# A change to a kernel

A Trainium2 kernel in Tile for eight cores. Each change is traced through the code before it is run; then its result is given, and at the end why.

## The inputs

From the reference program:

~~~python
kernel_name = 'mk_vit_tower_cls_d1_tok_img768_r4_b27b77'
~~~

The reference program's inputs, by name, type and shape, before any split over the cores:

~~~text
x: bfloat16 [64, 3, 224, 224]
cls_tok: bfloat16 [1, 1, 192]
L0_tok_W_proj: bfloat16 [192, 768]
L0_tok_b_proj: bfloat16 [192]
L0_attn_wq: bfloat16 [4, 192, 192]
L0_attn_wk: bfloat16 [4, 192, 192]
L0_attn_wv: bfloat16 [4, 192, 192]
L0_attn_wo: bfloat16 [4, 192, 192]
L0_attn_w_gate: bfloat16 [192, 768]
L0_attn_w_up: bfloat16 [192, 768]
L0_ffn_gate_w: bfloat16 [192, 4]
L0_ffn_gate_b: bfloat16 [4]
L0_ffn_gate_center: bfloat16 [4]
L0_ffn_w1: bfloat16 [4, 192, 768]
L0_ffn_b1: bfloat16 [4, 768]
L0_ffn_w2: bfloat16 [4, 768, 192]
L0_ffn_b2: bfloat16 [4, 192]
~~~

## The kernel

This version passes the check below.

~~~python
import numpy as np
import ml_dtypes
import concourse.bass as bass
from concourse import mybir
BF = mybir.dt.bfloat16
FH = mybir.dt.float16
F32 = mybir.dt.float32
AF = mybir.ActivationFunctionType
AL = mybir.AluOpType
AX = mybir.AxisListType
NB = 7
WID = [96, 96, 96, 96, 70, 38, 6]
WQ = [95, 95, 95, 95, 69, 37, 5]
LIM = 92416.0
OFF = [0, 96, 192, 288, 384, 454, 492]
PW = 498
S = 197
NTOK = 8 * S
def input_shard_spec():
    return {"x": (("core_a", "core_b", "hbm"), None, None, None)}
def _consts():
    bf = ml_dtypes.bfloat16
    ident = np.eye(128, dtype=bf)
    mask = np.zeros((128, PW), dtype=np.float32)
    for p in range(128):
        for j in range(NB):
            for r in range(WID[j]):
                k, q = 32 * j + p % 32, 32 * j + r
                if k < S and q < S and 0 <= q - k < 64:
                    mask[p, OFF[j] + r] = 1
    hm = np.zeros((128, 4), dtype=np.float32)
    for p in range(128):
        hm[p, (p // 16) % 4] = 1
    od = np.zeros((128, 3, 32), dtype=np.float32)
    for p in range(128):
        for v in range(3):
            for c in range(32):
                if c % 4 == p // 32 and (c % 16 // 4 == v or c % 16 >= 12):
                    od[p, v, c] = 1
    ex = np.zeros((128, 6, 2, 64), dtype=np.float32)
    for i in range(6):
        for g in range(2):
            for c in range(64):
                for lo in (0, 16):
                    ex[32 * (2 * (i % 2) + g) + lo + 4 * (i // 2) + c // 16, i, g, c] = 1
    lom = np.where(np.arange(128) % 32 >= 16, -1.0, 0.0).astype(np.float32)[:, None]
    p_, c_ = np.arange(128), np.arange(32)
    osum = (p_[:, None] // 16 == c_[None, :] % 8).astype(bf)
    hm8 = (p_[:, None] // 16 == np.arange(8)[None, :]).astype(np.float32)
    qi = 128 * np.arange(2)[None, :, None] + p_[:, None, None]
    dk = qi - np.arange(S)[None, None, :]
    mq = np.where((dk >= 0) & (dk < 64), 0.0, -1e30).astype(np.float32)
    return ident, mask.astype(bf), hm, od.astype(bf), ex.astype(bf), osum, hm8, mq, lom, np.zeros((1, 3 * 3136), dtype=bf)
def kernel(tc, ins, outs):
    nc = tc.nc
    out = outs[0]
    ident_d, mask_d, hm_d, od_d, ex_d, os_d, hm8_d, mq_d, lom_d, z_d = [nc.inline_tensor(a, name=f"cst{i}") for i, a in enumerate(_consts())]
    PSUM = bass.MemoryType.PSUM
    NT = [128] * 12 + [40]
    TS = [128, S - 128]
    COL = [128 * t for t in range(11)] + [1448, 1408]
    CH = [0, 384, 768, 1152, 1448, 1576]
    with tc.tile_pool(name="per", bufs=1) as per:
        identb = per.tile([128, 128], BF, name="identb")
        ident = per.tile([128, 128], FH, name="ident")
        identf = per.tile([128, 128], F32, name="identf")
        nc.sync.dma_start(out=identb[:], in_=ident_d[:, :])
        nc.vector.tensor_copy(ident[:], identb[:])
        nc.vector.tensor_copy(identf[:], identb[:])
        h = per.tile([128, 13, 192], BF, name="h")
        h2 = per.tile([128, 13, 192], F32, name="h2")
        x2T = per.tile([96, 2, NTOK], FH, name="x2T")
        eq = per.tile([128, 13, 4], F32, name="eq")
        nhalf = per.tile([128, 1], F32, name="nhalf")
        nc.vector.memset(nhalf[:], -0.5)
        CTILES = [[0, 1, 2], [3, 4, 5], [6, 7, 8], [9, 12, 10], [11]]
        PIECES = [[0, 1, 2], [3, 4, 5], [6], [7], [8], [9, 12], [10], [11]]
        PC = {t: (z, k) for z, tl in enumerate(PIECES) for k, t in enumerate(tl)}
        ys = []
        def layernorm(sp, items):
            st = sp.tile([128, 2, 6], F32, name="st", bufs=3)
            mv = sp.tile([128, 2, 2], F32, name="mv", bufs=3)
            ve = sp.tile([128, 2], F32, name="ve", bufs=3)
            rs = sp.tile([128, 2], F32, name="rs", bufs=3)
            for k, (src, dst, n) in enumerate(items):
                nc.vector.bn_stats(st[:n, k], src)
                nc.vector.bn_aggr(mv[:n, k], st[:n, k])
                nc.vector.tensor_scalar(ve[:n, k : k + 1], mv[:n, k, 1:2], 1e-5, None, AL.add)
                nc.gpsimd.tensor_tensor(rs[:n, k : k + 1], ve[:n, k : k + 1], nhalf[:n, :], AL.pow)
            for k, (src, dst, n) in enumerate(items):
                nc.vector.tensor_scalar(dst, src, mv[:n, k, 0:1], rs[:n, k : k + 1], AL.subtract, AL.mult)
        with tc.tile_pool(name="at", bufs=1) as at, \
                tc.tile_pool(name="ps_s", bufs=2, space=PSUM) as ps_s, \
                tc.tile_pool(name="ps_o", bufs=1, space=PSUM) as ps_o, \
                tc.tile_pool(name="ps_w", bufs=4, space=PSUM) as ps_w:
            wkc = tc.tile_pool(name="wk", bufs=2)
            wk = wkc.__enter__()
            wp = at.tile([96, 2, 768], BF, name="wp", tag="wp")
            nc.sync.dma_start(out=wp[:], in_=ins["L0_tok_W_proj"][:, :].rearrange("(m p) k -> p m k", p=96))
            X = at.tile([128, 4, 14, 224], BF, name="X", tag="X")
            x = ins["x"]
            raw = {}
            def load_x(b4, eng=nc.sync):
                for c in range(3):
                    for hf in range(2):
                        eng.dma_start(out=X[64 * hf + 16 * c : 64 * hf + 16 * c + 16, b4],
                                          in_=x[4 * hf + b4, c].rearrange("(hp ph) w -> ph hp w", ph=16))
            def load_w(eng, nm):
                if nm in ("w_gate", "w_up"):
                    raw[nm] = at.tile([96, 2, 768], BF, name="r" + nm, tag="r" + nm)
                    eng.dma_start(out=raw[nm][:], in_=ins["L0_attn_" + nm][:, :].rearrange("(m p) k -> p m k", p=96))
                else:
                    raw[nm] = at.tile([96, 8, 192], BF, name="r" + nm, tag="r" + nm)
                    eng.dma_start(out=raw[nm][:], in_=ins["L0_attn_" + nm][:, :, :].rearrange("e (m p) c -> p (e m) c", p=96))
            def cst(nm, shape, dt, src, eng=nc.gpsimd):
                t_ = at.tile(shape, dt, name=nm)
                eng.dma_start(out=t_[:], in_=src)
                return t_
            load_x(0, nc.sync)
            load_x(1, nc.sync)
            for b0, b1_ in ((0, 1), (1, 4)):
                for hf in range(2):
                    nc.gpsimd.dma_start(out=X[64 * hf + 48 : 64 * hf + 64, b0:b1_].rearrange("p b a w -> p (b a w)"),
                                        in_=z_d[:, 0 : (b1_ - b0) * 3136].to_broadcast([16, (b1_ - b0) * 3136]))
            bp = cst("bp", [96, 2], BF, ins["L0_tok_b_proj"][:].rearrange("(m p) -> p m", p=96))
            cls = cst("cls", [96, 2], BF, ins["cls_tok"][0, 0].rearrange("(m p) -> p m", p=96))
            load_w(nc.sync, "wk")
            load_w(nc.sync, "wq")
            load_w(nc.sync, "wv")
            load_w(nc.sync, "wo")
            load_w(nc.sync, "w_gate")
            load_w(nc.sync, "w_up")
            hm = cst("hm", [128, 4], F32, hm_d[:, :])
            osum = cst("osum", [128, 32], BF, os_d[:, :])
            mask = cst("mask", [128, PW], BF, mask_d[:, :])
            od = cst("od", [128, 3, 32], BF, od_d[:, :, :], nc.sync)
            ex = cst("ex", [128, 6, 2, 64], BF, ex_d[:, :, :, :], nc.sync)
            lom = cst("lom", [128, 1], F32, lom_d[:, :], nc.sync)
            gw = cst("gw", [96, 2, 4], BF, ins["L0_ffn_gate_w"][:, :].rearrange("(k p) e -> p k e", p=96), nc.sync)
            gb = at.tile([128, 8], BF, name="gb")
            nc.sync.dma_start(out=gb[:, 0:4], in_=ins["L0_ffn_gate_b"][:].unsqueeze(0).to_broadcast([128, 4]))
            nc.sync.dma_start(out=gb[:, 4:8], in_=ins["L0_ffn_gate_center"][:].unsqueeze(0).to_broadcast([128, 4]))
            gbc = at.tile([128, 4], F32, name="gbc")
            nc.vector.tensor_tensor(gbc[:], gb[:, 0:4], gb[:, 4:8], AL.subtract)
            b2 = at.tile([128, 4, 192], BF, name="b2")
            nc.sync.dma_start(out=b2[:].rearrange("p e c -> p (e c)"), in_=ins["L0_ffn_b2"][:, :].rearrange("e c -> (e c)").unsqueeze(0).to_broadcast([128, 768]))
            b1 = at.tile([128, 24], BF, name="b1")
            for e in range(4):
                nc.sync.dma_start(out=b1[:, 6 * e : 6 * e + 6], in_=ins["L0_ffn_b1"][e].rearrange("(m p) -> p m", p=128))
            one96 = at.tile([96, 128], BF, name="one96")
            nc.vector.memset(one96[:], 1.0)
            scl = at.tile([128, 8], F32, name="scl")
            hTl = at.tile([96, 2, 40], F32, name="hTl")
            oTl = at.tile([128, 6, 40], FH, name="oTl")
            W1, W2 = [], []
            def load_ffn():
                for e, (t1, t2) in enumerate(zip(("rwq", "rwk", "rwv", "rwo"), ("rw_gate", "rw_up", "wp", "wguT"))):
                    W1.append(at.tile([96, 2, 768], BF, name=f"w1_{e}", tag=t1))
                    nc.sync.dma_start(out=W1[e][:], in_=ins["L0_ffn_w1"][e].rearrange("(k p) n -> p k n", p=96))
                    W2.append(at.tile([128, 6, 192], BF, name=f"w2_{e}", tag=t2))
                    nc.sync.dma_start(out=W2[e][:], in_=ins["L0_ffn_w2"][e].rearrange("(m p) n -> p m n", p=128))
            fill = at.tile([128, 512], BF, name="fill")
            nc.vector.memset(fill[:], 0.0)
            warm = ps_s.tile([128, 512], F32, name="Sp")
            for _ in range(12):
                nc.tensor.matmul(warm[:], fill[:, 0:128], fill[:], start=True, stop=True)
            Wt = at.tile([128, 16, 192], BF, name="Wt", tag="Wt")
            nc.vector.memset(Wt[:], 0.0)
            for m in range(2):
                for q in range(2):
                    pt = ps_w.tile([128, 8, 96], BF, name="pt", tag="w")
                    for pw in range(8):
                        nc.tensor.transpose(pt[0:48, pw, :], wp[:, m, (8 * q + pw) :: 16], identb[0:96, 0:96])
                    nc.vector.tensor_copy(Wt[0:48, 8 * q : 8 * q + 8, 96 * m : 96 * m + 96], pt[0:48])
                    nc.scalar.copy(Wt[64:112, 8 * q : 8 * q + 8, 96 * m : 96 * m + 96], pt[0:48])
            WT = {}
            def prep_w(nm):
                WT[nm] = at.tile([128, 2, 768], BF, name="T" + nm)
                nc.gpsimd.memset(WT[nm][96:128], 0.0)
                for kk in range(2):
                    pt = ps_w.tile([128, 8, 96], BF, name="pt", tag="w")
                    for em in range(8):
                        nc.tensor.transpose(pt[0:96, em, :], raw[nm][:, em, 96 * kk : 96 * kk + 96], identb[0:96, 0:96])
                    nc.scalar.copy(WT[nm][0:96, kk, :], pt[0:96].rearrange("p a b -> p (a b)"))
            G = at.tile([128, 6, 384], FH, name="G")
            def prep_g():
                wguT = at.tile([96, 8, 384], BF, name="wguT", tag="wguT")
                for gi, nm in enumerate(("w_gate", "w_up")):
                    for m in range(2):
                        pt = ps_w.tile([128, 8, 96], BF, name="pt", tag="w")
                        for ek in range(8):
                            nc.tensor.transpose(pt[0:96, ek, :], raw[nm][:, m, 96 * ek : 96 * ek + 96], identb[0:96, 0:96])
                        nc.vector.tensor_copy(wguT[:, :, gi * 192 + m * 96 : gi * 192 + m * 96 + 96], pt[0:96])
                for i in range(6):
                    pg = ps_w.tile([128, 384], F32, name="pg", tag="w")
                    for hf in range(2):
                        gx = 2 * i + hf
                        e, gg = gx // 3, gx % 3
                        for kk in range(2):
                            nc.tensor.matmul(pg[64 * hf : 64 * hf + 64, :], raw["wo"][:, e * 2 + kk, gg * 64 : gg * 64 + 64],
                                             wguT[:, e * 2 + kk, :], start=kk == 0, stop=kk == 1)
                    nc.vector.tensor_copy(G[:, i, 0:192], pg[:, 0:192])
                    nc.vector.tensor_scalar(G[:, i, 192:384], pg[:, 192:384], 0.5, None, AL.mult)
            xT = at.tile([128, 2, 8, 224], FH, name="xT")
            nc.gpsimd.memset(xT[0:96, :, :, S:224], 0.0)
            nc.gpsimd.memset(xT[96:128], 0.0)
            vbds = []
            for z in range(2):
                v_ = at.tile([128, NB, 12, 64], FH, name=f"vbd{z}", tag=f"vbd{z}")
                vbds.append(v_)
            def tok_steps(p):
                pss = []
                d = {}
                def mm(m):
                    if m == 0:
                        pss.extend(ps_w.tile([96, 2, 196], F32, name="pk", tag="w") for _ in range(2))
                    for pw in range(16):
                        for hf in range(2):
                            nc.tensor.matmul(
                                pss[hf][:, m, :].rearrange("p (a b) -> p a b", b=14),
                                Wt[64 * hf : 64 * hf + 64, pw, 96 * m : 96 * m + 96],
                                X[64 * hf : 64 * hf + 64, p].rearrange("p hp (wp pw) -> p hp wp pw", pw=16)[:, :, :, pw],
                                start=pw == 0, stop=pw == 15)
                def ev():
                    d["hT"] = hT = wk.tile([96, 2, 2, S], F32, name="hT", bufs=1)
                    for hf in range(2):
                        nc.vector.tensor_copy(hT[:, :, hf, 0], cls[:])
                        for m in range(2):
                            nc.scalar.activation(hT[:, m, hf, 1:S], pss[hf][:, m, :], AF.Identity, bias=bp[:, m : m + 1])
                    nc.gpsimd.tensor_copy(hTl[:, :, 10 * p : 10 * p + 10], hT[:, :, 1, S - 10 : S])
                def ln(k2):
                    hT = d["hT"][:].rearrange("p m a s -> p m (a s)")
                    ns = [128, 128] if k2 == 0 else [128, 10]
                    pt = ps_w.tile([128, 2, 192], F32, name="pt2", tag="w")
                    for z in range(2):
                        k = 2 * k2 + z
                        for m in range(2):
                            nc.tensor.transpose(pt[: ns[z], z, 96 * m : 96 * m + 96], hT[:, m, 128 * k : 128 * k + ns[z]], identf[0:96, 0:96])
                    nz = 2 - k2
                    nc.scalar.copy(h[:, 3 * p + 2 * k2 : 3 * p + 2 * k2 + nz, :], pt[:, 0:nz, :])
                    if k2 == 0:
                        d["xh"] = wk.tile([128, 4, 192], FH, name="xh", bufs=3)
                    layernorm(wk, [(pt[: ns[z], z, :], d["xh"][: ns[z], 2 * k2 + z, :], ns[z]) for z in range(2)])
                def tr():
                    px = ps_w.tile([96, 2, 2 * S], FH, name="px", tag="w")
                    for k in range(4):
                        n = 128 if k < 3 else 10
                        for m in range(2):
                            nc.tensor.transpose(px[:, m, 128 * k : 128 * k + n], d["xh"][:n, k, 96 * m : 96 * m + 96], ident[:n, :n])
                    nc.vector.tensor_copy(xT[0:96, :, 2 * p : 2 * p + 2, 0:S], px[:].rearrange("p m (a s) -> p m a s", s=S))
                def hl():
                    pt = ps_w.tile([128, 192], F32, name="pt2", tag="w")
                    for m in range(2):
                        nc.tensor.transpose(pt[:40, 96 * m : 96 * m + 96], hTl[:, m, :], identf[0:96, 0:96])
                    nc.scalar.copy(h[:40, 12, :], pt[:40])
                L = [lambda: mm(0), lambda: mm(1), ev, lambda: ln(0), lambda: ln(1), tr]
                if p == 3:
                    L.append(hl)
                return L
            st8 = {}
            def prep_steps(s):
                d = st8[s] = {}
                d["vbd"] = vbds[s % 2]
                L = []
                def qk(nm, i2):
                    if nm not in d:
                        d[nm] = wk.tile([128, 6, 224 if nm == "wk" else 198], FH, name="t" + nm)
                        if nm == "wk":
                            nc.vector.memset(d[nm][:, :, 198:224], 0.0)
                    pq = ps_w.tile([128, 2, 198], F32, name="pq", tag="w")
                    for z in range(2):
                        for kk in range(2):
                            nc.tensor.matmul(pq[:, z, :], WT[nm][:, kk, 128 * (2 * i2 + z) : 128 * (2 * i2 + z) + 128], xT[:, kk, s, 0:198],
                                             start=kk == 0, stop=kk == 1)
                    if nm == "wk" and i2 == 1:
                        nc.vector.tensor_copy(d[nm][:, 2 * i2 : 2 * i2 + 2, 0:198], pq[:])
                    else:
                        nc.scalar.copy(d[nm][:, 2 * i2 : 2 * i2 + 2, 0:198], pq[:])
                def kb():
                    d["kbd"] = kbd = wk.tile([128, 6 * NB, 4, 32], FH, name="kbd")
                    for hh in range(4):
                        nc.vector.tensor_scalar(kbd[:, :, hh, :], d["wk"][:].rearrange("p i (j k) -> p (i j) k", k=32), hm[:, hh : hh + 1], None, AL.mult)
                def vv(j2):
                    if "vs" not in d:
                        d["vs"] = wk.tile([128, NB, 12, 16], FH, name="vs", bufs=1)
                    nj = min(2, NB - 2 * j2)
                    pv = ps_w.tile([128, 2, 192], F32, name="pv", tag="w")
                    for jz in range(nj):
                        j = 2 * j2 + jz
                        for kk in range(2):
                            for hh in range(4):
                                nc.tensor.matmul(pv[32 * hh : 32 * hh + 32, jz, :].rearrange("p (g d) -> p g d", d=16), xT[:, kk, s, 32 * j : 32 * j + 32],
                                                 WT["wv"][:, kk, :].rearrange("p (g h d) -> p g h d", h=4, d=16)[:, :, hh, :],
                                                 start=kk == 0, stop=kk == 1, tile_position=(0, 32 * hh), skip_group_check=True)
                    nc.scalar.copy(d["vs"][:, 2 * j2 : 2 * j2 + nj].rearrange("p a g d -> p a (g d)"), pv[:, 0:nj, :])
                def vb():
                    for hh in range(4):
                        nc.gpsimd.tensor_copy(d["vbd"][32 * hh : 32 * hh + 32, :, :, 16 * hh : 16 * hh + 16].rearrange("p a g d -> p (a g) d"),
                                              d["vs"][32 * hh : 32 * hh + 32].rearrange("p a g d -> p (a g) d"))
                def sq(nm):
                    d["s" + nm] = sq_ = wk.tile([128, 6, 198], BF, name="sq", bufs=1)
                    nc.vector.tensor_tensor(sq_[:], d[nm][:, :, 0:198], d[nm][:, :, 0:198], AL.mult)
                def norm(nm):
                    pn = ps_w.tile([96, 2, 198], F32, name="pn", tag="w")
                    for i2 in range(3):
                        nc.tensor.matmul(pn[32 * i2 : 32 * i2 + 32, :, :], osum[:], d["s" + nm][:, 2 * i2 : 2 * i2 + 2, :], start=True, stop=True,
                                         tile_position=(0, 32 * i2), skip_group_check=True)
                    d["m" + nm] = mx_ = wk.tile([96, 2], F32, name="nm_" + nm)
                    nc.vector.tensor_reduce(mx_[:], pn[:], AX.X, AL.max)
                def flag():
                    pf = wk.tile([96, 2], F32, name="pf")
                    nc.vector.tensor_tensor(pf[:], d["mwk"][:], d["mwq"][:], AL.mult)
                    fb = wk.tile([96, 2], BF, name="fb")
                    nc.vector.tensor_scalar(fb[:], pf[:], LIM, None, AL.is_ge)
                    pc = ps_w.tile([128, 2], F32, name="pc", tag="w")
                    nc.tensor.matmul(pc[:], one96[:], fb[:], start=True, stop=True)
                    cn = wk.tile([128, 1], F32, name="cn")
                    nc.vector.tensor_reduce(cn[:], pc[:], AX.X, AL.add)
                    nc.vector.tensor_scalar(scl[:, s : s + 1], cn[:], 0.5, 0.25, AL.is_lt, AL.mult)
                for i2 in range(3):
                    L.append(lambda i2=i2: qk("wk", i2))
                L.append(kb)
                L.append(lambda: sq("wk"))
                for i2 in range(3):
                    L.append(lambda i2=i2: qk("wq", i2))
                L.append(lambda: sq("wq"))
                L.append(lambda: norm("wk"))
                L.append(lambda: norm("wq"))
                L.append(flag)
                for j2 in range(4):
                    L.append(lambda j2=j2: vv(j2))
                L.append(vb)
                return L
            def emit_S(s, i):
                d = st8[s]
                Sp = [ps_s.tile([128, 512], F32, name="Sp") for _ in range(2)]
                for j in range(NB):
                    for g in range(2):
                        nc.tensor.matmul(Sp[g][:, OFF[j] : OFF[j] + WID[j]], d["kbd"][64 * g : 64 * g + 64, i * NB + j, :, :],
                                         d["wq"][64 * g : 64 * g + 64, i, 32 * j : 32 * j + WID[j]], start=j == 0, stop=j == NB - 1, skip_group_check=True)
                P = wk.tile([128, 2, PW], BF, name="P", bufs=6)
                for g in range(2):
                    nc.scalar.activation(P[:, g, :], Sp[g][:, 0:PW], AF.Exp, scale=scl[:, s : s + 1])
                eng = nc.gpsimd if i in (2, 5) else nc.vector
                eng.tensor_tensor(P[:], P[:], mask[:].unsqueeze(1).to_broadcast([128, 2, PW]), AL.mult)
                d["P", i] = P
            def emit_PV(s, i):
                d = st8[s]
                if i == 0:
                    d["ou"] = wk.tile([128, 6, S], F32, name="ou")
                if i % 2 == 0:
                    d["ops"] = ps_o.tile([128, 2, S], F32, name="ops")
                ops, P = d["ops"], d["P", i]
                for j in range(NB):
                    for g in range(2):
                        nc.tensor.matmul(ops[64 * g : 64 * g + 64, i % 2, 32 * j : 32 * j + WQ[j]], d["vbd"][:, j, 2 * i + g, :],
                                         P[:, g, OFF[j] : OFF[j] + WQ[j]], start=j == 0, stop=j == NB - 1,
                                         tile_position=(0, 64 * g), skip_group_check=True)
                if i % 2 == 1:
                    nc.scalar.copy(d["ou"][:, i - 1 : i + 1, :], ops[:])
            def emit_D(s, i):
                d = st8[s]
                if i == 1:
                    d["D"] = ps_o.tile([128, S], F32, name="Dps")
                for j in range(NB):
                    for ii in (i - 1, i):
                        for g in range(2):
                            hb = 32 * (2 * (ii % 2) + g)
                            nc.tensor.matmul(d["D"][hb : hb + 32, 32 * j : 32 * j + WQ[j]], od[:, ii // 2, :], d["P", ii][:, g, OFF[j] : OFF[j] + WQ[j]],
                                             start=(ii < 2 and j == 0), stop=(ii >= 4 and j == NB - 1), tile_position=(0, hb), skip_group_check=True)
                if i == 5 and s < 7:
                    emit_R(s)
            def emit_R(s):
                d = st8[s]
                rf = wk.tile([128, S], F32, name="rf", bufs=1)
                nc.vector.reciprocal(rf[:], d["D"][:])
                rh = wk.tile([128, S], BF, name="rh", bufs=1)
                nc.vector.tensor_copy(rh[:], rf[:])
                d["rb"] = rb = wk.tile([128, S], BF, name="rb")
                nc.vector.scalar_tensor_tensor(rb[:], rh[:], lom[:, 0:1], rf[:], AL.mult, AL.add)
            pair = {}
            def emit_pr(s, i2):
                d, p, a = st8[s], s // 2, s % 2
                if a == 0 and i2 == 0:
                    pair[p] = {"oT": wk.tile([128, 6, 2 * S], FH, name="oT")}
                oT = pair[p]["oT"]
                p_ = ps_w.tile([128, 2, S], F32, name="pr", tag="w")
                for z in range(2):
                    for g in range(2):
                        nc.tensor.matmul(p_[64 * g : 64 * g + 64, z, :], ex[:, 2 * i2 + z, g, :], d["rb"][:], start=True, stop=True,
                                         tile_position=(0, 64 * g), skip_group_check=True)
                nc.vector.tensor_tensor(oT[:, 2 * i2 : 2 * i2 + 2, S * a : S * a + S], d["ou"][:, 2 * i2 : 2 * i2 + 2, :], p_[:], AL.mult)
                if a == 1 and i2 == 2:
                    nc.gpsimd.tensor_copy(oTl[:, :, 10 * p : 10 * p + 10], oT[:, :, 384:394])
            def emit_gu(lhs, n, hs, h2s):
                pg = ps_w.tile([128, 384], F32, name="pgu", tag="w")
                for i in range(6):
                    nc.tensor.matmul(pg[:n, :], lhs(i), G[:, i, :], start=i == 0, stop=i == 5)
                th = wk.tile([128, 192], F32, name="th")
                nc.scalar.activation(th[:n], pg[:n, 0:192], AF.Tanh, scale=0.5)
                sg = th
                nc.vector.scalar_tensor_tensor(sg[:n], th[:n], 1.0, pg[:n, 0:192], AL.add, AL.mult)
                nc.vector.tensor_tensor(sg[:n], sg[:n], pg[:n, 192:384], AL.mult)
                nc.gpsimd.tensor_tensor(h2s, sg[:n], hs, AL.add)
            def gu(t):
                n, p, k = NT[t], t // 3, t % 3
                if t == 12:
                    emit_gu(lambda i: oTl[:, i, :], n, h[:n, t, :], h2[:n, t, :])
                else:
                    emit_gu(lambda i: pair[p]["oT"][:, i, 128 * k : 128 * k + 128], n, h[:n, t, :], h2[:n, t, :])
            def ln2(ts):
                if "xh" not in pair[min(ts[0] // 3, 3)]:
                    pair[ts[0] // 3]["xh"] = wk.tile([128, 4, 192], FH, name="xh2", tag="xh", bufs=3)
                layernorm(wk, [(h2[: NT[t], t, :], pair[min(t // 3, 3)]["xh"][: NT[t], t - 3 * min(t // 3, 3), :], NT[t]) for t in ts])
            def tr2(xh, ks, x2s):
                w = sum(n for _, n in ks)
                px = ps_w.tile([96, 2, w], FH, name="px", tag="w")
                o = 0
                for k, n in ks:
                    for m in range(2):
                        nc.tensor.transpose(px[:, m, o : o + n], xh[:n, k, 96 * m : 96 * m + 96], ident[:n, :n])
                    o += n
                nc.scalar.copy(x2s, px[:])
            def route(cols, ns, eqs):
                nt = len(ns)
                pr_ = ps_w.tile([128, 4, 4], F32, name="prt", tag="w")
                for z in range(nt):
                    o_ = pr_[: ns[z], z, :]
                    for kk in range(2):
                        nc.tensor.matmul(o_, cols(kk, z), gw[:, kk, :], start=kk == 0, stop=kk == 1, skip_group_check=True)
                sc = wk.tile([128, 4, 4], F32, name="sc", bufs=1)
                if nt == 4:
                    nc.vector.memset(sc[:, 3], 0.0)
                    nc.vector.tensor_tensor(sc[:40, 3], pr_[:40, 3], gbc[:40], AL.add)
                nc.vector.tensor_tensor(sc[:, 0:3], pr_[:, 0:3], gbc[:].unsqueeze(1).to_broadcast([128, 3, 4]), AL.add)
                mx = wk.tile([128, 4], F32, name="mx", bufs=1)
                nc.vector.tensor_reduce(mx[:, 0:nt], sc[:, 0:nt], AX.X, AL.max)
                nc.vector.tensor_tensor(eqs, sc[:, 0:nt], mx[:, 0:nt].unsqueeze(2).to_broadcast([128, nt, 4]), AL.is_ge)
                tk = wk.tile([128, 2, 4], F32, name="tk", bufs=1)
                nc.vector.tensor_copy(tk[:, 0, 0:nt], eqs[:, :, 0])
                for e in range(1, 4):
                    nc.vector.tensor_scalar(tk[:, 1, 0:nt], tk[:, 0, 0:nt], -1.0, 1.0, AL.mult, AL.add)
                    nc.vector.tensor_tensor(eqs[:, :, e], eqs[:, :, e], tk[:, 1, 0:nt], AL.mult)
                    if e < 3:
                        nc.vector.tensor_tensor(tk[:, 0, 0:nt], tk[:, 0, 0:nt], eqs[:, :, e], AL.add)
            def trp(p):
                if p < 3:
                    tr2(pair[p]["xh"], [(k, 128) for k in range(3)], x2T[:, :, 384 * p : 384 * p + 384])
                else:
                    tr2(pair[p]["xh"], [(0, 128), (1, 128), (3, 40), (2, 128)], x2T[:, :, 1152:1576])
            def rtp(p):
                nt = 4 if p == 3 else 3
                route(lambda kk, z: x2T[:, kk, COL[3 * p + z] : COL[3 * p + z] + NT[3 * p + z]], NT[3 * p : 3 * p + nt], eq[:, 3 * p : 3 * p + nt, :])
            ghs = {}
            ys.append(at.tile([128, 3, 192], BF, name="y0", tag="Wt"))
            def ups(c, lo, hi):
                n = CH[c + 1] - CH[c]
                if c not in ghs:
                    if c % 2 == 0:
                        g_ = at.tile([128, 24, 384], FH, name="gh", tag="X")
                        ghs[c] = [g_[:, 0:12], g_[:, 12:24]]
                    else:
                        ghs[c] = [at.tile([128, 12, 384], FH, name=f"gh1{z}", tag=f"vbd{z}")[:] for z in range(2)]
                gh = ghs[c]
                for em in range(lo, hi):
                    e, m = em // 6, em % 6
                    ph = ps_w.tile([128, 512], F32, name="ph", tag="w") if em % 2 else ps_s.tile([128, 512], F32, name="Sp")
                    for kk in range(2):
                        nc.tensor.matmul(ph[:, 0:n], W1[e][:, kk, 128 * m : 128 * m + 128], x2T[:, kk, CH[c] : CH[c] + n], start=kk == 0, stop=kk == 1)
                    nc.scalar.activation(gh[em // 12][:, em % 12, 0:n], ph[:, 0:n], AF.Gelu, bias=b1[:, em : em + 1])
            def badd(c):
                for t in CTILES[c]:
                    for e in range(4):
                        n = NT[t]
                        nc.vector.scalar_tensor_tensor(h2[:n, t, :], b2[:n, e, :], eq[:n, t, e : e + 1], h2[:n, t, :], AL.mult, AL.add)
            def downs(c, e, t):
                gh = ghs[c]
                n, o = NT[t], COL[t] - CH[c]
                z, k = PC[t]
                py = ps_w.tile([128, 192], F32, name="py", tag="w")
                for m in range(6):
                    nc.tensor.matmul(py[:n], gh[e // 2][:, 6 * (e % 2) + m, o : o + n], W2[e][:, m, :], start=m == 0, stop=m == 5)
                dst = h2[:n, t, :] if e < 3 else ys[z][:n, k, :]
                nc.vector.scalar_tensor_tensor(dst, py[:n], eq[:n, t, e : e + 1], h2[:n, t, :], AL.mult, AL.add)
            def slow_attention(xsel, dst):
                for a in range(2):
                    xb = wk.tile([96, 2, S], FH, name="xb", tag="vs", bufs=1)
                    nc.vector.tensor_copy(xb[:], xsel(a))
                    for i in range(6):
                        qs = {}
                        for nm in ("wq", "wk"):
                            pq = ps_w.tile([128, S], F32, name="pq", tag="w")
                            for kk in range(2):
                                nc.tensor.matmul(pq[:], WT[nm][0:96, kk, 128 * i : 128 * i + 128], xb[:, kk, :], start=kk == 0, stop=kk == 1)
                            qs[nm] = wk.tile([128, S], FH, name="f" + nm, tag="t" + nm)
                            nc.vector.tensor_copy(qs[nm][:], pq[:])
                        for kt in range(2):
                            pv = ps_w.tile([128, 128], F32, name="pv", tag="w")
                            for kk in range(2):
                                nc.tensor.matmul(pv[: TS[kt]], xb[:, kk, 128 * kt : 128 * kt + TS[kt]], WT["wv"][0:96, kk, 128 * i : 128 * i + 128],
                                                 start=kk == 0, stop=kk == 1)
                            for hh in range(8):
                                nc.vector.tensor_copy(fbk["vz"][: TS[kt], kt, hh, 16 * hh : 16 * hh + 16], pv[: TS[kt], 16 * hh : 16 * hh + 16])
                        oacc = ps_o.tile([128, 2, S], F32, name="ops")
                        for hh in range(8):
                            km = wk.tile([128, S], FH, name="km", tag="P", bufs=6)
                            nc.vector.tensor_scalar(km[:], qs["wk"][:], fbk["hm8"][:, hh : hh + 1], None, AL.mult)
                            for tt in range(2):
                                n = TS[tt]
                                ss = ps_s.tile([128, 512], F32, name="Sp")
                                nc.tensor.matmul(ss[:n, 0:S], qs["wq"][:, 128 * tt : 128 * tt + n], km[:], start=True, stop=True)
                                sm = wk.tile([128, S], F32, name="sm", tag="P", bufs=6)
                                nc.vector.tensor_tensor(sm[:n], ss[:n, 0:S], fbk["mq"][:n, tt, :], AL.add)
                                mx4 = wk.tile([128, 4], F32, name="mx4", bufs=1)
                                nc.vector.tensor_reduce(mx4[:n, 0:1], sm[:n], AX.X, AL.max)
                                nc.vector.tensor_scalar(sm[:n], sm[:n], mx4[:n, 0:1], -400.0, AL.subtract, AL.max)
                                nc.scalar.activation(sm[:n], sm[:n], AF.Exp, scale=0.25, accum_out=mx4[:n, 1:2])
                                nc.vector.reciprocal(mx4[:n, 2:3], mx4[:n, 1:2])
                                pn = wk.tile([128, S], FH, name="pnrm", tag="P", bufs=6)
                                nc.vector.tensor_scalar(pn[:n], sm[:n], mx4[:n, 2:3], None, AL.mult)
                                for kt in range(2):
                                    nk = TS[kt]
                                    pt_ = ps_w.tile([128, 128], FH, name="ptf", tag="w")
                                    nc.tensor.transpose(pt_[:nk, :n], pn[:n, 128 * kt : 128 * kt + nk], ident[:n, :n])
                                    ptS = wk.tile([128, 128], FH, name="ptS", bufs=1)
                                    nc.vector.tensor_copy(ptS[:nk, :n], pt_[:nk, :n])
                                    nc.tensor.matmul(oacc[:, 0, 128 * tt : 128 * tt + n], fbk["vz"][:nk, kt, hh, :], ptS[:nk, :n],
                                                     start=hh == 0 and tt == 0 and kt == 0, stop=hh == 7 and kt == 1, skip_group_check=True)
                        nc.vector.tensor_copy(dst(a)[:, i, :], oacc[:, 0, :])
            fbk = {}
            def fallback():
                fbk["hm8"] = wk.tile([128, 8], F32, name="hm8", bufs=1)
                nc.sync.dma_start(out=fbk["hm8"][:], in_=hm8_d[:, :])
                fbk["mq"] = wk.tile([128, 2, S], F32, name="mq", tag="sq", bufs=1)
                nc.sync.dma_start(out=fbk["mq"][:], in_=mq_d[:, :, :])
                fbk["vz"] = wk.tile([128, 2, 8, 128], FH, name="vz", tag="kbd")
                nc.vector.memset(fbk["vz"][:], 0.0)
                slow_attention(lambda a: xT[0:96, :, 6 + a, 0:S], lambda a: pair[3]["oT"][:, :, 0:S] if a == 0 else st8[7]["ou"][:])
                nc.vector.memset(st8[7]["D"][:], 1.0)
                with tc.For_i(0, 3, 1) as pi:
                    oT = wk.tile([128, 6, 2 * S], FH, name="oTf", tag="oT")
                    slow_attention(lambda a: xT[0:96, :, bass.ds(pi * 2 + a, 1), 0:S].rearrange("p m o s -> p m (o s)"), lambda a: oT[:, :, S * a : S * a + S])
                    nc.vector.tensor_copy(oTl[:, :, bass.ds(pi * 10, 10)], oT[:, :, 384:394])
                    hb = wk.tile([128, 3, 192], BF, name="hb", tag="xh", bufs=3)
                    nc.vector.tensor_copy(hb[:], h[:, bass.ds(pi * 3, 3), :])
                    h2b = wk.tile([128, 3, 192], F32, name="h2b", tag="kbd")
                    xhb = wk.tile([128, 4, 192], FH, name="xhb", tag="xh", bufs=3)
                    for k in range(3):
                        emit_gu(lambda i: oT[:, i, 128 * k : 128 * k + 128], 128, hb[:, k, :], h2b[:, k, :])
                        layernorm(wk, [(h2b[:, k, :], xhb[:, k, :], 128)])
                    x2b = wk.tile([96, 2, 384], FH, name="x2b", tag="twq")
                    tr2(xhb, [(k, 128) for k in range(3)], x2b[:])
                    eqb = wk.tile([128, 3, 4], F32, name="eqb", bufs=1)
                    route(lambda kk, z: x2b[:, kk, 128 * z : 128 * z + 128], [128] * 3, eqb[:])
                    nc.vector.tensor_copy(h2[:, bass.ds(pi * 3, 3), :], h2b[:])
                    nc.vector.tensor_copy(x2T[:, :, bass.ds(pi * 384, 384)], x2b[:])
                    nc.vector.tensor_copy(eq[:, bass.ds(pi * 3, 3), :], eqb[:])
            rvs = []
            def get_flag():
                fl = at.tile([128, 2], F32, name="fl")
                nc.vector.tensor_reduce(fl[:, 0:1], scl[:], AX.X, AL.min)
                nc.vector.tensor_scalar(fl[:, 1:2], fl[:, 0:1], 0.1, None, AL.is_lt)
                fli = at.tile([128, 1], mybir.dt.int32, name="fli")
                nc.vector.tensor_copy(fli[:], fl[:, 1:2])
                rvs.append(nc.values_load(fli[0:1, 0:1], min_val=0, max_val=1))
            def check():
                with tc.If(rvs[0] > 0, label="slow"):
                    fallback()
            plan = {}
            def at_unit(u, f):
                plan.setdefault(u, []).append(f)
            for p_ in range(4):
                t_ = tok_steps(p_)
                for du, f in zip((-12, -11, -11, -10, -10, -8, -6), t_):
                    at_unit(12 * p_ + du, f)
            for nm in ("wk", "wq", "wv"):
                at_unit(-9, lambda nm=nm: prep_w(nm))
            for s in range(8):
                f = prep_steps(s)
                for du, g_ in zip((-7, -7, -6, -6, -6, -6, -5, -5, -5, -4, -2, -1, -4, -4, -3, -3, -2), f):
                    at_unit(6 * s + du, g_)
                p = s // 2
                u0 = 6 * s + 11
                if s < 7:
                    for i2 in range(3):
                        at_unit(u0, lambda s=s, i2=i2: emit_pr(s, i2))
                if s % 2 == 0:
                    at_unit(u0 + 1 if p < 3 else 51, lambda p=p: gu(3 * p))
                    at_unit(u0 + 2 if p < 3 else 51, lambda p=p: ln2([3 * p]))
                elif s < 7:
                    at_unit(u0 + 1, lambda p=p: gu(3 * p + 1))
                    at_unit(u0 + 2, lambda p=p: gu(3 * p + 2))
                    at_unit(u0 + 3, lambda p=p: ln2([3 * p + 1, 3 * p + 2]))
                    at_unit(u0 + 5, lambda p=p: trp(p))
                    at_unit(u0 + 7, lambda p=p: rtp(p))
            for z, u_ in enumerate((-8, -3)):
                at_unit(u_, lambda z=z: nc.vector.memset(vbds[z][:], 0.0))
            at_unit(4, prep_g)
            at_unit(1, lambda: load_x(2))
            at_unit(8, lambda: load_x(3))
            at_unit(12, load_ffn)
            at_unit(41, get_flag)
            at_unit(48, lambda: tc.mark_branch_hint_location("slow", "LikelyTaken"))
            at_unit(49, check)
            at_unit(49, lambda: emit_R(7))
            for f in (lambda: ups(0, 0, 6), lambda: emit_pr(7, 0), lambda: emit_pr(7, 1), lambda: emit_pr(7, 2), lambda: ups(0, 6, 14),
                      lambda: gu(10), lambda: ups(0, 14, 19), lambda: gu(11), lambda: ups(0, 19, 24), lambda: gu(12), lambda: badd(0),
                      lambda: [downs(0, e, 0) for e in range(4)], lambda: ln2([10, 11]), lambda: ln2([12]), lambda: [downs(0, e, 1) for e in range(4)],
                      lambda: trp(3), lambda: rtp(3)):
                at_unit(52, f)
            for u in range(-12, 53):
                if 0 <= u < 48:
                    emit_S(u // 6, u % 6)
                if 0 <= u - 2 < 48:
                    emit_PV((u - 2) // 6, (u - 2) % 6)
                if u == 49:
                    emit_D(7, 5)
                elif 0 <= u - 3 < 47 and (u - 3) % 2 == 1:
                    emit_D((u - 3) // 6, (u - 3) % 6)
                for f in plan.get(u, ()):
                    f()
            wkc.__exit__(None, None, None)
            with tc.tile_pool(name="ff", bufs=1) as ff:
                ev = [ff.tile([128, 8, len(tl), 192], BF, name=f"ev{z}") for z, tl in enumerate(PIECES)]
                ys.extend(ff.tile([128, len(tl), 192], BF, name=f"y{z + 1}") for z, tl in enumerate(PIECES[1:]))
                nc.vector.memset(ys[5][:], 0.0)
                def store(z):
                    o = out[:, :, :].rearrange("(r b) s c -> s r b c", b=8)
                    qn = [0]
                    def st(rows, k, b, s0):
                        w = 4 if rows.stop - rows.start > 100 else 8
                        for rr in range(0, 8, w):
                            eng = nc.scalar if z == 7 and rr else nc.sync
                            eng.dma_start(out=o[s0 : s0 + rows.stop - rows.start, rr : rr + w, b, :], in_=ev[z][rows, rr : rr + w, k, :])
                    for k, t in enumerate(PIECES[z]):
                        p = t // 3
                        if t == 12:
                            for p in range(4):
                                st(slice(10 * p, 10 * p + 10), k, p + 4, S - 10)
                        elif t % 3 == 0:
                            st(slice(0, 128), k, p, 0)
                        elif t % 3 == 1:
                            st(slice(0, 69), k, p, 128)
                            st(slice(69, 128), k, p + 4, 0)
                        else:
                            st(slice(0, 128), k, p + 4, 59)
                with tc.collective(replica_groups=[list(range(8))], shared_outs=[e_[:] for e_ in ev], sems=len(PIECES)) as cc:
                    def send(z):
                        cc.remote_dma_broadcast_einops(ev[z][:].rearrange("p r t c -> p r (t c)"), ys[z][:].rearrange("p t c -> p (t c)"),
                                                       remote_sem=cc.sems[z], repeat="R p f -> S p R f")
                    def recv(z):
                        cc.wait_inc(cc.sems[z], 16, acquire=[ev[z][:]])
                        store(z)
                    def both(c, tiles, wait):
                        badd(c + 1)
                        steps = [(e, t) for t in tiles for e in range(4)]
                        done = 0
                        for z in range(12):
                            ups(c + 1, 2 * z, 2 * z + 2)
                            upto = len(steps) * (z + 1) // 12
                            for e, t in steps[done:upto]:
                                downs(c, e, t)
                                if e == 3 and t == PIECES[PC[t][0]][-1]:
                                    send(PC[t][0])
                                    if wait:
                                        recv(wait.pop(0))
                            done = upto
                    both(0, [2], [])
                    both(1, CTILES[1], [0])
                    both(2, CTILES[2], [1, 2, 3])
                    both(3, CTILES[3], [4, 5])
                    for e in range(4):
                        downs(4, e, 11)
                    send(7)
                    recv(6)
                    recv(7)
~~~

## The check

Each version is built for the chip and then run in the instruction-level simulator with its race detector on. The run must end, and the outputs must be finite and agree with the reference within bounds. A version can fail by a data race, a semaphore race, a deadlock, NaN or inf, wrong values, a read of memory that it has not written, or a refusal by the build. The simulator fills memory that was never written with NaN and refuses most reads of bytes that still belong to an earlier tile. Tile gives a tile its slot at its first write; tiles of one tag take their slots in the order in which the code first writes them, while other ready work may be reordered; a deadlock over slots is found when the kernel is built.

## Change 1, to the kernel above

~~~diff
--- before.py
+++ after.py
@@ -298,7 +298,7 @@
                         nc.gpsimd.tensor_copy(d["vbd"][32 * hh : 32 * hh + 32, :, :, 16 * hh : 16 * hh + 16].rearrange("p a g d -> p (a g) d"),
                                               d["vs"][32 * hh : 32 * hh + 32].rearrange("p a g d -> p (a g) d"))
                 def sq(nm):
-                    d["s" + nm] = sq_ = wk.tile([128, 6, 198], BF, name="sq", bufs=1)
+                    d["s" + nm] = sq_ = wk.tile([128, 6, 198], BF, name="sq", bufs=2)
                     nc.vector.tensor_tensor(sq_[:], d[nm][:, :, 0:198], d[nm][:, :, 0:198], AL.mult)
                 def norm(nm):
                     pn = ps_w.tile([96, 2, 198], F32, name="pn", tag="w")
@@ -531,7 +531,7 @@
             def fallback():
                 fbk["hm8"] = wk.tile([128, 8], F32, name="hm8", bufs=1)
                 nc.sync.dma_start(out=fbk["hm8"][:], in_=hm8_d[:, :])
-                fbk["mq"] = wk.tile([128, 2, S], F32, name="mq", tag="sq", bufs=1)
+                fbk["mq"] = wk.tile([128, 2, S], F32, name="mq", tag="sq", bufs=2)
                 nc.sync.dma_start(out=fbk["mq"][:], in_=mq_d[:, :, :])
                 fbk["vz"] = wk.tile([128, 2, 8, 128], FH, name="vz", tag="kbd")
                 nc.vector.memset(fbk["vz"][:], 0.0)
@@ -571,13 +571,13 @@
                 plan.setdefault(u, []).append(f)
             for p_ in range(4):
                 t_ = tok_steps(p_)
-                for du, f in zip((-12, -11, -11, -10, -10, -8, -6), t_):
+                for du, f in zip((-12, -11, -11, -10, -10, -8) if p_ == 0 else (-16, -15, -15, -14, -13, -9, -6), t_):
                     at_unit(12 * p_ + du, f)
             for nm in ("wk", "wq", "wv"):
                 at_unit(-9, lambda nm=nm: prep_w(nm))
             for s in range(8):
                 f = prep_steps(s)
-                for du, g_ in zip((-7, -7, -6, -6, -6, -6, -5, -5, -5, -4, -2, -1, -4, -4, -3, -3, -2), f):
+                for du, g_ in zip((-7, -7, -6, -6, -6, -6, -5, -5, -5, -2, -2, -1, -4, -4, -3, -3, -2), f):
                     at_unit(6 * s + du, g_)
                 p = s // 2
                 u0 = 6 * s + 11
~~~

### Trace

1. Hunks in order.
   - `sq`: the tag `sq` in pool `wk` goes from 1 to 2 slots of [128, 6, 198] BF.
   - `mq` in `fallback`: same tag, `bufs=2`.
   - `tok_steps` units: p=0 keeps its own; p≥1 moves to (-16, -15, -15, -14, -13, -9, -6). This touches `pk`, `pt2`, `px` (ps_w tag `w`), `hT`, `xh`, `xT`.
   - `prep_steps`: `norm("wk")` moves from -4 to -2.

2. Are the earlier token steps traced after their inputs? With p=1, `mm(0)` is at unit -4, inside `range(-12, 53)`, and `load_x(1)` is issued up front. With p=2 it is at 8, after `load_x(2)` at 1. With p=3 it is at 20, after `load_x(3)` at 8. `Wt` is written before the unit loop. The six units for p=0 match its six steps, and `hl` for p=3 lands at 30, after its last `hTl` write in `ev` at 21. No read precedes its writer.

3. Slots for these steps. `hT` (bufs=1): p=1 writes at -3 and last reads at -1; p=2 writes at 9; p=3 at 21. `xh` (bufs=3): token tiles live -2..3, 10..15, 22..27; the `ln2` tiles live 13..22, 25..34, 37..46, 51..52. At most two overlap. `pk` holds two of four `w` banks from `mm(0)` to `ev`, one unit later; the other two still turn over, and `ev` waits only on matmuls and on a free `hT`. No cycle appears.

4. `tr` for p≥1 writes `xT[0:96, :, 2 * p : 2 * p + 2, 0:S]` at 12p-9; the first `qk` of s=2p is at 12p-7. For p=3 that is 27 against 29. Closed by that order.

5. `sq` order for s=0: `sq("wk")` at -6, `sq("wq")` at -5, both norms at -2, `flag` at -1. In this traced order two tiles can be live together, and the tag has two slots for them. The next `sq("wk")` (s=1) is at 0, after both norms. For s=7 the norms are at 40, `flag` at 41, and `get_flag`, appended later, also at 41. `emit_S(s, 0)` at 6s follows `flag` at 6s-1. Values are unchanged.

6. Does the extra slot fit? `wk` is opened inside `at` and `per`, so all three are live. Tile pads SBUF to 32 bytes per partition, and a tag takes the largest tile times `bufs`.
   - `per`: identities 1024, `h` 4992, `h2` 9984, `x2T` 6304, `eq` 224, `nhalf` 32: 22560.
   - `at`: `wp` 3072, `X` 25088, six raw weights 18432, `Wt` 6144, three `WT` 9216, `G` 4608, `wguT` 6144, `xT` 7168, two `vbd` 21504. That is 101376.
   - `at` small: `mask` 1024, `ex` 1536, `b2` 1536, `fill` 1024, `oTl` 480, `hTl` 320, `one96` 256, `od` 192, `osum` 64, `b1` 64, and ten of 32 (`bp`, `cls`, `hm`, `lom`, `gw`, `gb`, `gbc`, `scl`, `fl`, `fli`): 6816. `at` totals 108192.

7. `wk` after the change:
   - layernorm tiles 480, `hT` 3168, `xh` 3×1536 = 4608;
   - `twk` 2×2688 = 5376, `twq` 2×2400 = 4800, `kbd` 2×10752 = 21504, `vs` 2688;
   - `sq` 2×2400 = 4800;
   - `nm_*` 128, `pf`/`fb`/`cn` 192, `P` 6×2016 = 12096, `ou` 2×4736 = 9472;
   - `rf` 800, `rh` 416, `rb` 832, `oT` 2×4736 = 9472, `th` 1536;
   - `sc` 64, `mx` 32, `tk` 32, `hm8` 32, `mx4` 32, `ptS` 256, `eqb` 64: 512.

   Sum: 82880.

8. Total: 22560 + 108192 + 82880 = 213632 bytes. The Trainium skill's SBUF page gives 224 KiB active less 16 KiB of DMA-descriptor scratch, about 208 KiB, which is 212992. The excess is 640 bytes. Before the change the sum was 2400 less, 211232, which fits with 1760 bytes free; this agrees with the passing version. Without the padding the new sum would be 212434, just inside, so the result leans on the 32-byte padding and on the exact limit. `ff` opens only after `wkc.__exit__`, so it does not add here.

9. Weighing: ordering, slots and values close in steps 2 to 5. The one fault is space: the second `sq` slot needs 2400 bytes where about 1760 remain. Pool placement happens at build, before any simulation, so a refusal for lack of SBUF would be met first. The narrow margin leaves some chance that it fits.

Verdict before the run: the build refuses it (chance of passing: 30 in 100).

### Result

The version was refused by the build.

~~~text
ValueError: Not enough space for pool "wk" with 80.9375 kb per partition, max_allocated=0 in MemoryType.SB. There was 80.15625 kb per partition left
Pool allocated at kernel.py:114
~~~

## Trying a fix

Steps 7 to 9 found it. The message confirms `wk` at 80.9375 kb, 82880 bytes, against 80.15625 kb, 82080 bytes: 800 over, not 640. The second `sq` slot set it off. Giving `fill` the later `wguT` slot frees 1024 bytes.

~~~diff
--- before.py
+++ after.py
@@ -160,5 +160,5 @@
                     W2.append(at.tile([128, 6, 192], BF, name=f"w2_{e}", tag=t2))
                     nc.sync.dma_start(out=W2[e][:], in_=ins["L0_ffn_w2"][e].rearrange("(m p) n -> p m n", p=128))
-            fill = at.tile([128, 512], BF, name="fill")
+            fill = at.tile([128, 512], BF, name="fill", tag="wguT")
             nc.vector.memset(fill[:], 0.0)
             warm = ps_s.tile([128, 512], F32, name="Sp")
~~~

`at` shrinks by 1024 bytes, so `wk` finds 83104 for its 82880, with 224 spare. `fill` is written and last read by the twelve warm matmuls before the unit loop; `wguT` first writes that slot in `prep_g` at unit 4, and `w2_3` at 12, so no wait closes a cycle. The tag keeps its 6144-byte size. Some risk remains from faults that the refusal hid in the earlier token steps, although their slots and readers close on paper. Chance of passing: 88 in 100.

The patched version passed the check.

The run confirms that 1024 bytes taken from `at` are enough. It says nothing of each moved unit alone, and the patched version was not run on a chip. The patch cures the fault and keeps the whole change. It gives up the separate bytes of `fill`, so the first write of `wguT` now waits for the warm-up matmuls. Tag `G`, also first written in `prep_g` and larger than `fill`, may be another place for it; that was not tried.

## Why change 1 failed

The rule comes from the message: a pool's whole size must fit in what the open pools leave, here `per` and `at`. With one slot of `sq`, `wk` needed 80480 bytes, so 1600 were spare; another padded slot of 2400 does not fit in them. The moved units in `plan` add no bytes. The padding is stated for Tile.

On a chip. The build refuses this version, so no program exists and nothing reaches a chip.

The trace in hindsight. Step 8 decided it, on step 7's sum. Two numbers are false. Step 8, "The excess is 640 bytes": it is 800. Steps 8 and 9, "1760 bytes free" and "about 1760 remain": the old margin was 1600. Both come from one gap: the printed tiles of `per` and `at` recount to 22560 + 108192 = 130752, as the trace has them, which would leave 82240. The other 160 bytes stand in no printed line. The result settles the doubt that the narrow margin might fit. Steps 2 to 5 found no ordering or slot fault, and the patched version, which keeps those moves, passed.

To carry over. When a change adds bytes to a pool in a nearly full SBUF, by another slot, a larger tile or a new tag, add up every tag of all open pools in padded bytes, and allow for a small shortfall (160 bytes here) that no printed line explains.
